# A change to a kernel

A Trainium2 kernel in raw Bass. Each change is traced through the code before it is run; then its result is given, and at the end why.

## The kernel

This version passes the check below. Parts that the changes do not touch are left out, as marked.

~~~python
import concourse.bass as bass
from concourse import mybir
from contextlib import ExitStack
F32 = mybir.dt.float32
I32 = mybir.dt.int32
BF16 = mybir.dt.bfloat16
F16 = mybir.dt.float16
ALU = mybir.AluOpType
ACT = mybir.ActivationFunctionType
AX_X = mybir.AxisListType.X
D = 128
MUL = 32
TILE = 128
TPC = 4
CH = TILE * TPC
LN_EPS = 1e-5
# ... lines 17 to 23 left out
PROJ, ROW2, ROW2_P, ROW2_X, ROW2_D = D + 16, 272, 8, 136, 264
class Chunk:
    def __init__(self, i, slot, turn, ring):
        self.i, self.slot, self.turn, self.ring = i, slot, turn, ring
    def has(self, back):
        return not isinstance(self.i, int) or self.i >= back
    def count(self, back=0):
        return self.i + (1 - back)
    def slot_used(self):
        return not isinstance(self.turn, int) or self.turn > 0
    def landed(self, amount, back=0):
        return (self.turn + (1 - back)) * amount
def run_chunks(eng, n, ring, lags, body, base=0):
    deep = max(lags)
    before = base // ring
# ... lines 39 to 52 left out
def hold(eng, w):
    eng.sem_inc(w["held"], 1)
class Phase:
    def __init__(self, nc, ctx, tag):
        self.nc, self.ctx, self.tag, self.taken = nc, ctx, tag, []
    def sb(self, name, shape, dt=F32):
        return self.ctx.enter_context(self.nc.sbuf_tensor(f"{self.tag}_{name}", shape, dt))
    def ps(self, name, shape=(128, 512), dt=F32):
        return self.ctx.enter_context(self.nc.psum_tensor(f"{self.tag}_{name}", list(shape), dt))
    def sem(self, name):
        s = self.nc.alloc_semaphore(f"{self.tag}_{name}")
        self.taken.append(s)
        return s
    def sems(self, name, n):
        return [self.sem(f"{name}{k}") for k in range(n)]
# ... lines 68 to 71 left out
def tiles(t):
    return t.rearrange("p (t c) -> p t c", t=TPC)
def ln_stats(nc, y, stats, mv, tiles_of=range(TPC), at=0):
    for t in tiles_of:
        nc.vector.bn_stats(stats[:, at + t, :], y[:, t, :])
def ln_aggregate(nc, stats, mv, n):
    last = None
    for t in range(n):
        last = nc.vector.bn_aggr(mv[:, t, :], stats[:, t, :])
    return last
def ln_rstd(nc, act, mv, rstd, eps):
    nc.scalar.activation(rstd, mv, ACT.Ln, bias=eps[:, 0:1])
    act.drain()
    return nc.scalar.activation(rstd, rstd, ACT.Exp, scale=-0.5)
def ln_twice_rstd(nc, act, var, rstd, w):
    nc.scalar.activation(rstd[:, 0, :], var, ACT.Ln, bias=w["eps"][:, 0:1])
    nc.scalar.activation(rstd[:, 1, :], var, ACT.Ln, bias=w["eps2"][:, 0:1], scale=1.0 + LN_EPS)
    act.drain()
    return nc.scalar.activation(rstd[:, :, :], rstd[:, :, :], ACT.Exp, scale=-0.5)
def ln_apply(nc, out, y, mv, rstd):
    last = None
    for t in range(TPC):
        last = nc.vector.tensor_scalar(out[:, t, :], y[:, t, :], mv[:, t, 0:1], rstd[:, t:t + 1],
                                       ALU.subtract, ALU.mult)
    return last
def transpose4(nc, out, rows, ident):
    last = None
    for t in range(TPC):
        last = nc.tensor.transpose(out[:, t * TILE:(t + 1) * TILE], rows[:, t, :], ident[:, :])
    return last
def spread(nc, out, cols, ident):
    last = None
    for t in range(TPC):
        last = nc.tensor.matmul(out[:, t * TILE:(t + 1) * TILE], cols[:, t:t + 1].to_broadcast([128, 128]),
                                ident[:, :], start=True, stop=True)
# ... lines 107 to 109 left out
def build_constants(nc, P, g, A):
# ... lines 111 to 136 left out
    with ExitStack() as ctx:
        Q = Phase(nc, ctx, "prep")
# ... lines 139 to 146 left out
        bias = Q.sb("bias", [3, 2, TPC, D])
# ... lines 148 to 153 left out
        zeroed, made, loaded, transposed, turned, combined, centred, flipped = (
            Q.sem(n) for n in ("zeroed", "made", "loaded", "transposed", "turned", "combined", "centred", "flipped"))
# ... lines 156 to 169 left out
                def load(dst, src):
                    sp.dma_start(dst, src, allow_slow_non_contiguous=True).then_inc(loaded, 16)
                    n_loads[0] += 1
# ... lines 173 to 320 left out
def build_isolated(nc, g, w, T, A):
    N = g.N
# ... lines 323 to 325 left out
    with ExitStack() as ctx:
        P = Phase(nc, ctx, "iso")
        R = 4
        x_in = P.sb("x_in", [128, R, TPC, D])
        xT, x2T = P.sb("xT", [128, 2, CH]), P.sb("x2T", [128, 2, CH])
        x1 = P.sb("x1", [128, R, TPC, D])
        row2 = P.sb("row2", [128, R, TPC, ROW2])
# ... lines 333 to 335 left out
        stats, mv = P.sb("stats", [128, 4, 6]), P.sb("mv", [128, TPC, 2])
        square = P.sb("square", [128, TPC])
        rstd = P.sb("rstd", [128, 2, TPC])
        shift = P.sb("shift", [128, TPC])
        ps_xT, ps_x2T = P.ps("ps_xT"), P.ps("ps_x2T")
# ... lines 341 to 354 stand in the diff
            return part.rearrange("(p t) c -> p t c", t=TPC)
        def pair(ps):
            return ps[:, :].rearrange("p (t c) -> p t c", t=TPC)
        def steps(cs):
            return next(c.i + k + 1 for c, k in zip(cs, LAGS) if c is not None)
        with nc.Block() as block:
            @block.sync
            def _(sp):
                def step(cs):
                    t0, x1c, w2 = cs
                    if t0 is not None:
                        if t0.has(R):
                            sp.wait_ge(pe_["xT"], t0.count(R))
                        sp.dma_start(x_in[:, t0.slot], rows(T.x, t0)).then_inc(x_loaded[t0.slot], 16)
                    def store(c, name, table, tile, sem):
                        sp.wait_ge(sem, c.count())
                        if isinstance(c.i, int) and c.i == n - 1:
                            sp.wait_ge(stored[name][(n - 2) % R], 16 * turns(n - 1, (n - 2) % R, R))
                        sp.dma_start(rows(table, c), tile).then_inc(stored[name][c.slot], 16)
                    if x1c is not None:
# ... lines 375 to 384 stand in the diff
            def _(pool):
                nc.gpsimd.memset(square[:, :], 1.0)
                nc.gpsimd.memset(rstd[:, :, :], 1.0)
                nc.gpsimd.memset(mv[:, :, :], 1.0)
                pool.drain()
# ... lines 390 to 419 stand in the diff
                def step(cs):
                    t0, z1, _, t2, w2 = cs
# ... lines 422 to 447 left out
            def _(act):
# ... lines 449 to 451 left out
                def step(cs):
                    t0, z1, _, t2, w2 = cs
# ... lines 454 to 458 left out
                    if w2 is not None:
                        act.wait_ge(pe_["w"], w2.count())
                        keep_projection(nc, row2[:, w2.slot], pair(ps_w)).then_inc(ac_["row"], 1)
                    if t2 is not None:
# ... lines 463 to 469 stand in the diff
                        last.then_inc(ac_["x2"], 1)
# ... lines 471 to 481 left out
                    act.wait_ge(ve_["stats"], steps(cs))
# ... lines 483 to 488 left out
            def _(dve):
                v = nc.vector
                dve.wait_ge(made, 1)
                def step(cs):
                    _, _, x1c, t2, _ = cs
# ... lines 494 to 525 left out
def project(nc, out, xT, w):
    for t in range(TPC):
        nc.tensor.matmul(out[:, t, 0:PROJ], xT[:, t * TILE:(t + 1) * TILE], w["W2x"][:, :], start=True, stop=False)
        last = nc.tensor.matmul(out[:, t, ROW2_P:ROW2_X], w["ones3"][:, :], w["bias2"][:, 0:D], start=False, stop=True)
    return last
# ... lines 531 to 533 left out
class Sizes:
    def __init__(self, N, E):
        self.N, self.E = N, E
        self.NQ = -(-N // 128)
        self.LE = 125
        self.GT = 4
        self.TT = E // self.LE
        assert E % self.LE == 0 and self.TT % (2 * self.GT) == 0
        self.ED = -(-E // CH) * CH
        self.EC = -(-2 * E // CH) * CH
class Tables:
    pass
def build_sort(nc, g, w, T, A):
    N, E, NQ, LE, GT, TT = g.N, g.E, g.NQ, g.LE, g.GT, g.TT
    GE = GT * LE
# ... lines 549 to 557 stand in the diff
        quot = P.sb("quot", [LE, 2 * TT])
# ... lines 559 to 561 left out
        earlier = P.sb("earlier", [LE, LE])
        below = P.sb("below", [128, 128])
# ... lines 564 to 570 stand in the diff
        oh_lane = P.sb("oh_lane", [LE, 4, 128], BF16)
        oh_quot = P.sb("oh_quot", [LE, 4, NQ], BF16)
        key_row = P.sb("key_row", [128, 2, GE], I32)
# ... lines 574 to 580 left out
        at_d = P.sb("at_d", [LE, 2, GT], I32)
        out_c = P.sb("out_c", [LE, 2, GT, 2], I32)
        out_d = P.sb("out_d", [LE, 2, GT, REC], I32)
# ... lines 584 to 590 stand in the diff
            P.sem(s) for s in ("oh_ready", "updated", "run_copied", "looked", "selected"))
        row_ready, row_used, rec_ready = P.sem("row_ready"), P.sem("row_used"), P.sem("rec_ready")
        keys_landed, attrs_landed, scattered = (P.sems(s, 2) for s in ("keys_landed", "attrs_landed", "scattered"))
        padded = P.sem("padded")
        A_keys = [A["dst"], A["src"]]
        def col(t, c):
            return t[:, c.i:c.i + 1] if isinstance(c.i, int) else t[:, bass.ds(c.i, 1)]
        def group(c):
            s = c.slot // GT
            return Chunk(c.turn * 2 + s, s, c.turn, 2)
        def seg(t, start, size):
            return t[start:start + size] if isinstance(start, int) else t[bass.ds(start, size)]
# ... lines 603 to 615 stand in the diff
                    n_pads += 1
                    at = 1 + used
# ... lines 618 to 622 left out
                def step(cs):
                    c = cs[0]
                    k = step.k
                    first = c.i - k * (TT // GT)
                    if not isinstance(first, int):
                        first = sp.snap(first)
# ... lines 629 to 633 left out
                    if k == 0:
# ... lines 635 to 637 left out
                        for lo, hi, name in ((W_SH, W_SH + N_SH, "edge_attr_4"), (W_LEN, W_LEN + N_LEN, "edge_attr_10")):
                            src = seg(A[name], start, GE)
# ... lines 640 to 666 left out
                def step(cs):
                    c = cs[0]
                    pool.wait_ge(rec_ready, c.count())
                    hold(pool, w)
                    for t in range(GT):
                        pool.indirect_dma_start(T.rec_c, bass.IndirectOffsetOnAxis(ap=at_c[:, c.slot, t:t + 1], axis=0),
                                                out_c[:, c.slot, t, :], None, bounds_check=bound_c, oob_is_err=False)\
                            .then_inc(scattered[c.slot], 16)
                        if step.k == 0:
                            pool.indirect_dma_start(T.rec_d, bass.IndirectOffsetOnAxis(ap=at_d[:, c.slot, t:t + 1], axis=0),
                                                    out_d[:, c.slot, t, :], None, bounds_check=bound_d, oob_is_err=False)\
                                .then_inc(scattered[c.slot], 16)
# ... lines 679 to 686 left out
                    def step(cs):
                        c = cs[0]
                        pe.wait_ge(oh1, c.count())
                        nc.tensor.matmul(ps_look[k][0][:, 0:NQ], oh_lane[:, c.slot % 4, :], oh_quot[:, c.slot % 4, :],
                                         start=isinstance(c.i, int) and c.i == k * TT,
                                         stop=isinstance(c.i, int) and c.i == k * TT + TT - 1).then_inc(hist_done, 1)
# ... lines 693 to 716 left out
            def _(act):
# ... lines 718 to 720 left out
                def step(cs):
                    c = cs[0]
                    if isinstance(c.i, int) and c.i == 2 * TT - 1:
                        return
                    act.wait_ge(updated, c.i + 2)
                    if c.has(1):
                        act.wait_ge(looked, c.count(1))
                    nc.scalar.activation(running[:, (c.slot + 1) % 2, :], ps_run[:, 0:NQ], ACT.Copy).then_inc(run_copied, 1)
                run_chunks(act, 2 * TT, RING, [0], step)
            @block.vector
# ... lines 731 to 737 stand in the diff
                dve.drain()
                v.tensor_copy(lane[:, :], part[:, :])
# ... lines 740 to 748 left out
                def step(cs):
                    if cs[0].has(4):
                        dve.wait_ge(hist_done, cs[0].count(4))
                    one_hots(cs[0], cs[0].slot % 4, oh1)
# ... lines 753 to 763 left out
                dve.drain()
# ... lines 765 to 771 stand in the diff
                        dve.drain()
# ... lines 773 to 797 left out
                        for i in range(2 if k == 0 else 1):
                            first = rank[:, c.slot % 2:c.slot % 2 + 1] if i == 0 else 0.0
# ... lines 800 to 834 left out
    RING = 8
    def __init__(self, P, nc, g, w, table, width, n, backwards):
        self.nc, self.g, self.w, self.table, self.width, self.n, self.back = nc, g, w, table, width, n, backwards
        R = self.RING
        self.rec = P.sb("rec", [128, R, TPC, width], I32)
        self.near = P.sb("near", [128, R, 2, TPC], I32)
        self.same = P.sb("same", [128, R, 2, TPC], BF16)
        self.inner = P.sb("inner", [128, R, TPC])
        self.row = P.sb("row", [128, R, TPC])
        self.to = P.sb("to", [128, R, TPC], I32)
        self.of = P.sb("of", [128, R, 2, TPC], I32)
        self.landed = P.sems("rec_landed", R)
        self.ready = P.sem("idx_ready")
# ... lines 848 to 852 left out
    def rows(self, t, start, off=0):
        part = t[start + off:start + off + CH] if isinstance(start, int) else t[bass.ds(start + off, CH)]
        return part
    def load(self, sp, c, start):
        R = self.rows
        with self.nc.allow_non_contiguous_dma(reason="one word per slot"):
            sp.dma_start(self.rec[:, c.slot], R(self.table, start, 1).rearrange("(t p) w -> p t w", p=128))\
              .then_inc(self.landed[c.slot], 16)
            for k in range(2):
                sp.dma_start(self.near[:, c.slot, k, :],
                             R(self.table, start, 2 * k)[:, 0].rearrange("(t p) -> p t", p=128))\
                  .then_inc(self.landed[c.slot], 16)
# ... lines 865 to 869 left out
        first, last = (1, 0) if self.back else (0, 1)
# ... lines 871 to 904 left out
    return t[:, 0:1] if S.back else t[:, CH - 1:CH]
# ... lines 906 to 982 stand in the diff
    with ExitStack() as ctx:
# ... lines 984 to 990 stand in the diff
        xsT = P.sb("xsT", [128, CH])
# ... lines 992 to 996 left out
        part = P.sb("part", [128, 3, CH])
# ... lines 998 to 1000 left out
        stats, mv = P.sb("stats", [128, 4, 6]), P.sb("mv", [128, 4, 2])
        rstd, shift = P.sb("rstd", [128, 4]), P.sb("shift", [128, 4])
        ps_w = [P.ps(f"ps{k}") for k in range(3)]
        ps_g1, ps_g2, ps_m, ps_o, ps_z = (P.ps("ps_" + k) for k in ("g1", "g2", "m", "o", "z"))
        pe_ = {k: P.sem("pe_" + k) for k in ("tr", "h", "m", "s", "g", "w", "o", "z")}
        ac_ = {k: P.sem("ac_" + k) for k in ("tr", "h", "m", "s", "rstd", "out")}
        ve_ = {k: P.sem("ve_" + k) for k in ("part", "msg", "agg", "y", "stats", "shift")}
        gathered, scattered, saved = P.sems("gathered", R), P.sems("scattered", R), P.sems("saved", R)
        with nc.Block() as block:
            @block.sync
            def _(sp):
                def step(cs):
# ... lines 1013 to 1024 left out
                    if c is not None:
                        start = S.start(sp, c)
                        sp.wait_ge(ac_["out"], c.count())
                        hold(sp, w)
# ... lines 1029 to 1035 stand in the diff
            def _(pool):
                bound = pool.to_reg(g.N - 1)
                def step(cs):
                    c = cs[0]
                    if c is not None:
                        pool.wait_ge(S.ready, c.count())
                        hold(pool, w)
                        S.gather(pool, c, 0, xs, T.x, bound, gathered)
                        S.gather(pool, c, 1, xd, T.x, bound, gathered)
                    c = cs[1]
                    if c is not None:
                        pool.wait_ge(ac_["out"], c.count())
                        hold(pool, w)
                        S.scatter(pool, c, out, T.x1, bound, scattered)
# ... lines 1050 to 1155 left out
            def _(dve):
                v = nc.vector
                def step(cs):
# ... lines 1159 to 1202 left out
                    if mix is not None:
# ... lines 1204 to 1207 left out
                        v.tensor_tensor(part[:, 2, :], ps_g2[:, :], sh[:, 0, :], ALU.mult).then_inc(ve_["part"], 1)
                    if f_y is not None:
# ... lines 1210 to 1216 stand in the diff
def apply_rows(nc, out, y, shift, rstd):
    last = None
    for t in range(TPC):
        last = nc.scalar.activation(out[:, t, :], y[:, t, :], ACT.Identity, bias=shift[:, t:t + 1],
                                    scale=rstd[:, t:t + 1])
    return last
def build_layer1(nc, g, w, T, A):
    n = g.ED // CH
    with ExitStack() as ctx:
# ... lines 1226 to 1232 stand in the diff
        x2T = P.sb("x2T", [128, 2, CH])
        xsT = P.sb("xsT", [128, CH])
# ... lines 1235 to 1241 left out
        stats, mv = P.sb("stats", [128, 4, 6]), P.sb("mv", [128, 4, 2])
        rstd, shift = P.sb("rstd", [128, 4]), P.sb("shift", [128, 4])
        ps = [P.ps(f"ps{k}") for k in range(4)]
        ps_x2T, ps_w = P.ps("ps_x2T"), P.ps("ps_w", (128, 2 * CH))
        projected = ps_w[:, :].rearrange("p (t c) -> p t c", t=TPC)
        pe_ = {k: P.sem("pe_" + k) for k in ("tr", "trd", "m", "z", "x2T", "w")}
        ac_ = {k: P.sem("ac_" + k) for k in ("tr", "trd", "m", "inv", "rstd", "out", "x2T", "row")}
        ve_ = {k: P.sem("ve_" + k) for k in ("sum", "mean", "y", "stats", "shift")}
        gathered, scattered, loaded = P.sems("gathered", R), P.sems("scattered", R), P.sems("loaded", R)
        with nc.Block() as block:
# ... lines 1252 to 1264 stand in the diff
                    hold(sp, w)
# ... lines 1266 to 1273 stand in the diff
                def step(cs):
                    c = cs[0]
                    if c is not None:
                        pool.wait_ge(S.ready, c.count())
                        hold(pool, w)
                        S.gather(pool, c, 0, xs, T.x1, bound, gathered)
                    c = cs[1]
                    if c is not None:
                        pool.wait_ge(ac_["row"], c.count())
                        hold(pool, w)
                        S.scatter(pool, c, out, T.row2, bound, scattered)
                run_chunks(pool, n, R, [0, 6], step)
                for s in range(R):
                    pool.wait_ge(scattered[s], 64 * turns(n, s, R))
            @block.tensor
            def _(pe):
# ... lines 1290 to 1300 stand in the diff
                            pe.wait_ge(ac_["tr"], a.count(1))
                        transpose4(nc, ps[0], xs[:, a.slot], w["ident"]).then_inc(pe_["tr"], 1)
                        if a.has(1):
                            pe.wait_ge(ac_["m"], a.count(1))
                        spread(nc, ps[2], S.same[:, a.slot, 0, :], w["identb"]).then_inc(pe_["m"], 1)
                        pe.wait_ge(loaded[a.slot], a.landed(16))
# ... lines 1307 to 1312 stand in the diff
                        if b.has(1):
                            pe.wait_ge(ve_["y"], b.count(1))
# ... lines 1315 to 1321 left out
                    if t2 is not None:
# ... lines 1323 to 1325 left out
                        transpose4(nc, ps_x2T, out[:, t2.slot, :, ROW2_X:ROW2_X + D], w["ident"]).then_inc(pe_["x2T"], 1)
                run_chunks(pe, n, R, [0, 1, 2, 3], step)
            @block.scalar
            def _(act):
# ... lines 1330 to 1336 stand in the diff
                            act.wait_ge(ve_["sum"], a.count(1))
                        ac(xsT[:, :], ps[0][:, :], ACT.Copy).then_inc(ac_["tr"], 1)
                        act.wait_ge(pe_["m"], a.count())
                        ac(mask[:, :], ps[2][:, :], ACT.Copy).then_inc(ac_["m"], 1)
# ... lines 1341 to 1356 left out
                    if d is not None:
                        act.wait_ge(pe_["x2T"], d.count())
                        if d.has(2):
                            act.wait_ge(pe_["w"], d.count(2))
                        ac(x2T[:, d.slot % 2, :], ps_x2T[:, :], ACT.Copy).then_inc(ac_["x2T"], 1)
# ... lines 1362 to 1383 stand in the diff
                            dve.wait_ge(ac_["out"], d.count(1))
# ... lines 1385 to 1392 stand in the diff
                        dve.wait_ge(ac_["tr"], a.count())
                        dve.wait_ge(ac_["m"], a.count())
                        scan(nc, S, degree[:, k, :], mask[:, :], ones[:, :],
                             None if first else edge_col(S, degree[:, 1 - k, :]), ALU.mult, ALU.add)
# ... lines 1397 to 1423 stand in the diff
    x34 = T.x34.rearrange("n k d -> n (k d)")
    halves = T.row2.rearrange("n (k c) -> (n k) c", k=2)
    HALF = ROW2 // 2
    IDX, SC, SEG, ROW, FIN = 0, 2, 3, 4, 5
    with ExitStack() as ctx:
        P = Phase(nc, ctx, "l2")
        S = Slots(P, nc, g, w, T.rec_c, 2, n, False)
        R = S.RING
# ... lines 1432 to 1452 left out
        stats, mv = P.sb("stats", [128, 4, 6]), P.sb("mv", [128, 4, 2])
        rstd, shift = P.sb("rstd", [128, 2, TPC]), P.sb("shift", [128, 2, TPC])
# ... lines 1455 to 1460 left out
        made = P.sem("made")
        pe_ = {k: P.sem("pe_" + k) for k in ("step", "value", "rows")}
        ac_ = {k: P.sem("ac_" + k) for k in ("spread", "exp", "share", "elu", "rstd", "out")}
        ve_ = {k: P.sem("ve_" + k) for k in ("score", "drop", "num", "top", "z", "y", "stats", "shift")}
# ... lines 1465 to 1468 left out
                def step(cs):
                    c = cs[0]
                    start = S.start(sp, c)
                    if c.slot_used():
                        sp.wait_ge(scattered[c.slot], c.landed(64, 1))
                    hold(sp, w)
                    S.load(sp, c, start)
# ... lines 1476 to 1684 left out
def build_layer3(nc, g, w, T, A):
    n = g.ED // CH
    x_rows = T.x34.rearrange("n k d -> (n k) d")
    IDX, PRE, TURN, REL, KVQ, SEG, ROW, FIN = range(8)
    with ExitStack() as ctx:
        P = Phase(nc, ctx, "l3")
        S = Slots(P, nc, g, w, T.rec_d, REC, n, False)
        R = S.RING
        xs, xd, out = (P.sb(k, [128, R, TPC, D]) for k in ("xs", "xd", "out"))
        xsT, xdT = P.sb("xsT", [128, 2, CH]), P.sb("xdT", [128, 4, CH])
        kind, dt = P.sb("kind", [128, 2, TPC]), P.sb("dt", [128, 2, TPC])
# ... lines 1696 to 1712 left out
        stats, mv = P.sb("stats", [128, 4, 6]), P.sb("mv", [128, 4, 2])
        rstd, shift = P.sb("rstd", [128, 4]), P.sb("shift", [128, 4])
        ps_q_xs, ps_v_xd, ps_pick_h, ps_den, ps_k_rel, ps_fresh, ps_step, ps_num = (
            P.ps("ps_" + k) for k in ("q_xs", "v_xd", "pick_h", "den", "k_rel", "fresh", "step", "num"))
        pe_ = {k: P.sem("pe_" + k) for k in ("step", "z", "kvq", "xs", "pick", "pick2", "xd", "h", "rel", "dw")}
        ac_ = {k: P.sem("ac_" + k) for k in ("out", "q", "exp", "xs", "pick", "pick2", "xd", "h", "rstd", "edw", "edt")}
        ve_ = {k: P.sem("ve_" + k) for k in ("shift", "pick", "pick2", "drop", "y", "qk", "num", "stats",
                                             "msg", "dt")}
        made = P.sem("made")
# ... lines 1722 to 1725 left out
                def step(cs):
                    c = cs[0]
                    start = S.start(sp, c)
                    if c.slot_used():
                        sp.wait_ge(ve_["y"], c.count(R))
                    hold(sp, w)
                    S.load(sp, c, start)
# ... lines 1733 to 2003 left out
def build_program(nc, A, stage="all"):
    g = Sizes(A["x"].shape[0], A["src"].shape[0])
    T = Tables()
    T.x = A["x"]
    def table(name, shape, dt=F32):
        return A[name] if name in A else nc.dram_tensor(name, shape, dt).ap()
    T.x1, T.row2, T.x1_slot = table("x1", [g.N, D]), table("row2", [g.N, ROW2]), table("x1_slot", [g.ED, D])
# ... lines 2011 to 2019 stand in the diff
        for s in order[:last]:
# ... lines 2021 to 2028 left out
def kernel(**inputs):
# ... lines 2030 to 2034 left out
    arrays, A = {}, {}
    for name in _INS:
        a = np.atleast_1d(np.ascontiguousarray(inputs[name]))
        arrays[name] = a
        A[name] = nc.dram_tensor(name, a.shape, _mybir.dt.from_np(a.dtype), kind="ExternalInput").ap()
    n, d = inputs["x"].shape
    A["x34"] = nc.dram_tensor("x34", [n, 2, d], _mybir.dt.float32, kind="ExternalOutput").ap()
# ... lines 2042 to 2044 left out
~~~

## The check

Each version is built for the chip and then run in the instruction-level simulator with its race detector on. The run must end, and the outputs must be finite and agree with the reference within bounds. A version can fail by a data race, a semaphore race, a deadlock, NaN or inf, wrong values, a read of memory that it has not written, or a refusal by the build. The simulator fills memory that was never written with NaN and refuses most reads of bytes that still belong to an earlier tile.

## Change 1, to the kernel above

~~~diff
--- before.py
+++ after.py
@@ -341,14 +341,12 @@
         ps_z = [P.ps(f"ps_z{k}", (128, 2 * CH)) for k in range(2)]
         ps_w = P.ps("ps_w", (128, 2 * CH))
         x_loaded = P.sems("x_loaded", R)
-        stored = {k: P.sems("stored_" + k, R) for k in ("x1", "row2", "x34")}
+        stored = {k: P.sems("stored_" + k, R) for k in ("x1", "row2")}
         pe_ = {k: P.sem("pe_" + k) for k in ("xT", "z", "x2T", "w")}
         ac_ = {k: P.sem("ac_" + k) for k in ("xT", "x2", "x2T", "row", "rstd")}
         ve_ = {k: P.sem("ve_" + k) for k in ("shift", "x1", "h", "stats")}
         made = P.sem("made")
-        GN = 8
-        edge_dst, edge_nv = P.sb("edge_dst", [g.LE, GN], I32), P.sb("edge_nv", [g.LE, GN])
-        dst_loaded, nv_fetched, nv_stored = P.sem("dst_loaded"), P.sem("nv_fetched"), P.sem("nv_stored")
+        dst_loaded, words_loaded, nv_fetched = P.sem("dst_loaded"), P.sem("words_loaded"), P.sem("nv_fetched")
         def rows(table, c):
             start = N - CH if isinstance(c.i, int) and c.i == n - 1 else c.i * CH
             part = table[start:start + CH] if isinstance(start, int) else table[bass.ds(start, CH)]
@@ -375,10 +373,8 @@
                         store(x1c, "x1", T.x1, x1[:, x1c.slot], ve_["x1"])
                     if w2 is not None:
                         store(w2, "row2", T.row2, row2[:, w2.slot], ac_["row"])
-                        store(w2, "x34", T.x34.rearrange("n k d -> n (k d)"),
-                              row2[:, w2.slot, :, ROW2_P:ROW2_D], ac_["row"])
                 run_chunks(sp, n, R, [T0, X1 + 2, W2 + 2], step)
-                for name in ("x1", "row2", "x34"):
+                for name in ("x1", "row2"):
                     for s in range(R):
                         sp.wait_ge(stored[name][s], 16 * turns(n, s, R))
             @block.gpsimd
@@ -390,30 +386,29 @@
                 nc.gpsimd.memset(shift[:, :], 0.0).then_inc(made, 1)
                 bound = pool.to_reg(N - 1)
                 node_vec = A["node_vec"].rearrange("(n a) -> n a", a=1)
-                def step(cs):
-                    c = cs[0]
-                    start = c.i * (GN * g.LE)
-                    if not isinstance(start, int):
-                        start = pool.snap(start)
-                    def edges(t):
-                        part = t[start:start + GN * g.LE] if isinstance(start, int) else t[bass.ds(start, GN * g.LE)]
-                        return part.rearrange("(j p) -> p j", p=g.LE)
-                    if c.has(1):
-                        pool.wait_ge(nv_stored, c.count(1) * 16)
+                def edges(t):
+                    return t.rearrange("(j p) -> p j", p=g.LE)
+                GN = 25
+                def part(k):
+                    return slice(k * GN, (k + 1) * GN)
+                with nc.allow_non_contiguous_dma(reason="one word per edge"):
+                    pool.dma_start(T.ends[:, 0, part(0)], edges(A["dst"])[:, part(0)]).then_inc(dst_loaded, 16)
+                    for k in range(g.TT // GN):
+                        pool.wait_ge(dst_loaded, 16 * (k + 1))
                         hold(pool, w)
-                    with nc.allow_non_contiguous_dma(reason="one word per edge"):
-                        pool.dma_start(edge_dst[:, :], edges(A["dst"])).then_inc(dst_loaded, 16)
-                        pool.wait_ge(dst_loaded, c.count() * 16)
-                        hold(pool, w)
-                        for j in range(GN):
-                            pool.indirect_dma_start(edge_nv[:, j:j + 1], None, node_vec,
-                                                    bass.IndirectOffsetOnAxis(ap=edge_dst[:, j:j + 1], axis=0),
+                        if k + 1 < g.TT // GN:
+                            pool.dma_start(T.ends[:, 0, part(k + 1)], edges(A["dst"])[:, part(k + 1)]).then_inc(dst_loaded, 16)
+                        for j in range(k * GN, (k + 1) * GN):
+                            pool.indirect_dma_start(T.nv[:, j:j + 1], None, node_vec,
+                                                    bass.IndirectOffsetOnAxis(ap=T.ends[:, 0, j:j + 1], axis=0),
                                                     bounds_check=bound, oob_is_err=False).then_inc(nv_fetched, 16)
-                        pool.wait_ge(nv_fetched, c.count() * (16 * GN))
-                        hold(pool, w)
-                        pool.dma_start(edges(T.nv_edge), edge_nv[:, :]).then_inc(nv_stored, 16)
-                run_chunks(pool, g.TT // GN, 1, [0], step)
-                pool.wait_ge(nv_stored, 16 * (g.TT // GN))
+                        if k > 0:
+                            pool.wait_ge(words_loaded, 16 * 3 * k)
+                            hold(pool, w)
+                        for word, name in ((T.ends[:, 1], "src"), (T.kind, "edge_type_64"), (T.ew, "edge_weight")):
+                            pool.dma_start(word[:, part(k)], edges(A[name])[:, part(k)]).then_inc(words_loaded, 16)
+                pool.wait_ge(nv_fetched, 16 * g.TT)
+                pool.wait_ge(words_loaded, 16 * 3 * (g.TT // GN))
             @block.tensor
             def _(pe):
                 mm = nc.tensor.matmul
@@ -463,7 +458,6 @@
                         act.wait_ge(ve_["shift"], t2.count())
                         if t2.slot_used():
                             act.wait_ge(stored["row2"][t2.slot], t2.landed(16, 1))
-                            act.wait_ge(stored["x34"][t2.slot], t2.landed(16, 1))
                         for t in range(TPC):
                             last = ac(row2[:, t2.slot, t, ROW2_X:ROW2_X + D], y2[:, t2.slot % 2, t, :], ACT.Identity,
                                       bias=shift[:, t:t + 1], scale=rstd[:, 1, t:t + 1])
@@ -549,9 +543,7 @@
     RING = 2 * GT
     with ExitStack() as ctx:
         P = Phase(nc, ctx, "sort")
-        ends = P.sb("ends", [LE, 2, TT], I32)
-        kind = P.sb("kind", [LE, TT], I32)
-        ew = P.sb("ew", [LE, TT])
+        ends, kind, ew, nv = T.ends, T.kind, T.ew, T.nv
         part = P.sb("part", [LE, 2 * TT], I32)
         key = P.sb("key", [LE, 2 * TT])
         lane = P.sb("lane", [LE, 2 * TT])
@@ -564,7 +556,6 @@
         zeros = P.sb("zeros", [128, NQ])
         hist = P.sb("hist", [128, 2, NQ])
         base = P.sb("base", [128, 2, NQ])
-        nv = P.sb("nv", [LE, TT])
         row_sum = P.sb("row_sum", [128, 2])
         row_pre = P.sb("row_pre", [128, 2])
         running = P.sb("running", [128, 2, NQ])
@@ -584,7 +575,7 @@
         pad = P.sb("pad", [128, REC], I32)
         ps_look = [[P.ps(f"look{k}{s}") for s in range(2)] for k in range(3)]
         ps_run = P.ps("run")
-        ends_loaded, words_loaded, made = P.sem("ends_loaded"), P.sem("words_loaded"), P.sem("made")
+        made = P.sem("made")
         oh1, hist_done = P.sem("oh1"), P.sem("hist_done")
         sums_ready, pre_done, base_ready = P.sem("sums_ready"), P.sem("pre_done"), P.sem("base_ready")
         oh_ready, updated, run_copied, looked, selected = (
@@ -603,13 +594,7 @@
         with nc.Block() as block:
             @block.sync
             def _(sp):
-                with nc.allow_non_contiguous_dma(reason="one word per edge"):
-                    for k in range(2):
-                        sp.dma_start(ends[:, k, :], A_keys[k].rearrange("(j p) -> p j", p=LE)).then_inc(ends_loaded, 16)
-                    sp.dma_start(kind[:, :], A["edge_type_64"].rearrange("(j p) -> p j", p=LE)).then_inc(words_loaded, 16)
-                    sp.dma_start(ew[:, :], A["edge_weight"].rearrange("(j p) -> p j", p=LE)).then_inc(words_loaded, 16)
-                    sp.dma_start(nv[:, :], T.nv_edge.rearrange("(j p) -> p j", p=LE)).then_inc(words_loaded, 16)
-                    sp.wait_ge(made, 1)
+                sp.wait_ge(made, 1)
                 n_pads = 0
                 for table, width, used, slots in ((T.rec_c, 2, 2 * E, g.EC), (T.rec_d, REC, E, g.ED)):
                     sp.dma_start(table[0:1, :], pad[0:1, 0:width]).then_inc(padded, 16)
@@ -731,7 +716,6 @@
             def _(dve):
                 v = nc.vector
                 dve.wait_ge(made, 1)
-                dve.wait_ge(ends_loaded, 16 * 2)
                 both = ends[:, :, :].rearrange("p k j -> p (k j)")
                 v.tensor_copy(key[:, :], both)
                 v.tensor_scalar(part[:, :], both, 127, None, ALU.bitwise_and)
@@ -765,7 +749,6 @@
                 v.tensor_tensor(base[:, :, :], base[:, :, :], hist[:, :, :], ALU.subtract)
                 dve.drain()
                 v.scalar_tensor_tensor(base[:, 0, :], base[:, 0, :], 1.0, base[:, 1, :], ALU.add, ALU.add).then_inc(base_ready, 1)
-                dve.wait_ge(words_loaded, 16 * 3)
                 for k in range(2):
                     def step(cs):
                         c = cs[0]
@@ -906,77 +889,85 @@
 def turns(n, slot, ring):
     return (n - slot + ring - 1) // ring
 class Finish:
-    EXP, RSTD, SAVE = 1, 3, 7
-    def __init__(self, P, nc, g, w, R, first, source, into, Y, SHIFT):
-        self.nc, self.g, self.w, self.R, self.first, self.source, self.into = nc, g, w, R, first, source, into
-        self.Y, self.SHIFT, self.APPLY = Y, SHIFT, 4
-        self.row = P.sb("f_row", [128, R, TPC, 2 * D])
-        self.low, self.y = P.sb("f_low", [128, 2, TPC, D]), P.sb("f_y", [128, 4, TPC, D])
-        self.stats, self.mv = P.sb("f_stats", [128, 4, 6]), P.sb("f_mv", [128, 2, TPC, 2])
-        self.rstd, self.shift = P.sb("f_rstd", [128, 4, 2, TPC]), P.sb("f_shift", [128, 2, 2, TPC])
+    EXP, Y, RSTD, APPLY, SAVE = 1, 2, 3, 4, 6
+    FT, RING = 8, 4
+    def __init__(self, P, nc, g, w, source, into):
+        self.nc, self.g, self.w, self.source, self.into = nc, g, w, source, into
+        FT, R = self.FT, self.RING
+        self.rows = FT * TILE
+        self.n = -(-g.N // self.rows)
+        self.row = P.sb("f_row", [128, R, FT, 2 * D])
+        self.low, self.y = P.sb("f_low", [128, 2, FT, D]), P.sb("f_y", [128, R, FT, D])
+        self.stats, self.mv = P.sb("f_stats", [128, FT, 6]), P.sb("f_mv", [128, R, FT, 2])
+        self.rstd = P.sb("f_rstd", [128, R, FT])
+        self.shift = P.sb("f_shift", [128, R, FT])
         self.loaded, self.stored = P.sems("f_loaded", R), P.sems("f_stored", R)
         self.exped, self.applied, self.rooted = (P.sem("f_" + k) for k in ("exped", "applied", "rooted"))
         self.read, self.measured, self.shifted = (P.sem("f_" + k) for k in ("read", "measured", "shifted"))
+    def quarter(self, c):
+        return Chunk(c.i, c.slot % self.RING, c.turn * 2 + c.slot // self.RING, self.RING)
     def part(self, table, tile, c):
-        at = (c.i + self.first) * CH
+        at = c.i * self.rows
         if isinstance(at, int):
-            k = min(TILE, (self.g.N - at) // TPC)
-            return table[at:at + k * TPC].rearrange("(p t) c -> p t c", t=TPC), tile[0:k]
-        return table[bass.ds(at, CH)].rearrange("(p t) c -> p t c", t=TPC), tile
+            k = min(TILE, (self.g.N - at) // self.FT)
+            return table[at:at + k * self.FT].rearrange("(p t) c -> p t c", t=self.FT), tile[0:k]
+        return table[bass.ds(at, self.rows)].rearrange("(p t) c -> p t c", t=self.FT), tile
     def load(self, sp, c):
+        c = self.quarter(c)
         if c.slot_used():
-            sp.wait_ge(self.stored[c.slot], c.landed(16, 1))
+            sp.wait_ge(self.read, c.count(self.RING))
         rows, tile = self.part(self.source, self.row[:, c.slot], c)
         sp.dma_start(tile, rows).then_inc(self.loaded[c.slot], 16)
     def write_back(self, sp, c):
+        c = self.quarter(c)
         sp.wait_ge(self.applied, c.count())
-        rows, tile = self.part(self.into, self.row[:, c.slot], c)
+        rows, tile = self.part(self.into, self.y[:, c.slot], c)
         sp.dma_start(rows, tile).then_inc(self.stored[c.slot], 16)
     def exp(self, act, c):
+        c = self.quarter(c)
         act.wait_ge(self.loaded[c.slot], c.landed(16))
         if c.has(2):
             act.wait_ge(self.read, c.count(2))
         self.nc.scalar.activation(self.low[:, c.slot % 2], self.row[:, c.slot, :, 0:D], ACT.Exp).then_inc(self.exped, 1)
     def add(self, dve, c):
+        c = self.quarter(c)
         dve.wait_ge(self.exped, c.count())
-        if c.has(4):
-            dve.wait_ge(self.applied, c.count(4))
-        self.nc.vector.scalar_tensor_tensor(self.y[:, c.slot % 4], self.row[:, c.slot, :, 0:D], 0.0,
+        if c.slot_used():
+            dve.wait_ge(self.stored[c.slot], c.landed(16, 1))
+        self.nc.vector.scalar_tensor_tensor(self.y[:, c.slot], self.row[:, c.slot, :, 0:D], 0.0,
                                             self.row[:, c.slot, :, D:2 * D], ALU.max, ALU.add)
     def add_low(self, dve, c):
-        y = self.y[:, c.slot % 4]
+        y = self.y[:, c.slot % self.RING]
         self.nc.vector.scalar_tensor_tensor(y, self.low[:, c.slot % 2], 1.0, y, ALU.min, ALU.add).then_inc(self.read, 1)
     def take_stats(self, dve, c):
-        for t in range(TPC):
-            self.nc.vector.bn_stats(self.stats[:, t, :], self.y[:, c.slot % 4, t, :])
+        for t in range(self.FT):
+            self.nc.vector.bn_stats(self.stats[:, t, :], self.y[:, c.slot % self.RING, t, :])
     def aggregate(self, dve, c):
-        for t in range(TPC):
-            last = self.nc.vector.bn_aggr(self.mv[:, c.slot % 2, t, :], self.stats[:, t, :])
+        for t in range(self.FT):
+            last = self.nc.vector.bn_aggr(self.mv[:, c.slot % self.RING, t, :], self.stats[:, t, :])
         last.then_inc(self.measured, 1)
     def root(self, act, c):
+        k = c.slot % self.RING
         act.wait_ge(self.measured, c.count())
-        ln_twice_rstd(self.nc, act, self.mv[:, c.slot % 2, :, 1], self.rstd[:, c.slot % 4], self.w).then_inc(self.rooted, 1)
+        self.nc.scalar.activation(self.rstd[:, k, :], self.mv[:, k, :, 1], ACT.Ln, bias=self.w["eps2"][:, 0:1],
+                                  scale=1.0 + LN_EPS)
+        act.drain()
+        self.nc.scalar.activation(self.rstd[:, k, :], self.rstd[:, k, :], ACT.Exp, scale=-0.5).then_inc(self.rooted, 1)
     def make_shift(self, dve, c):
+        k = c.slot % self.RING
         dve.wait_ge(self.rooted, c.count())
-        if c.has(2):
-            dve.wait_ge(self.applied, c.count(2))
-        k = c.slot % 2
-        for i in range(2):
-            last = self.nc.vector.scalar_tensor_tensor(self.shift[:, k, i, :], self.mv[:, k, :, 0], -1.0,
-                                                       self.rstd[:, c.slot % 4, i, :], ALU.mult, ALU.mult)
-        last.then_inc(self.shifted, 1)
+        self.nc.vector.scalar_tensor_tensor(self.shift[:, k, :], self.mv[:, k, :, 0], -1.0, self.rstd[:, k, :],
+                                            ALU.mult, ALU.mult).then_inc(self.shifted, 1)
     def apply(self, act, c):
+        k = c.slot % self.RING
         act.wait_ge(self.shifted, c.count())
-        k = c.slot % 2
-        for t in range(TPC):
-            for i in range(2):
-                last = self.nc.scalar.activation(self.row[:, c.slot, t, i * D:(i + 1) * D], self.y[:, c.slot % 4, t, :],
-                                                 ACT.Identity, bias=self.shift[:, k, i, t:t + 1],
-                                                 scale=self.rstd[:, c.slot % 4, i, t:t + 1])
+        for t in range(self.FT):
+            last = self.nc.scalar.activation(self.y[:, k, t, :], self.y[:, k, t, :], ACT.Identity,
+                                             bias=self.shift[:, k, t:t + 1], scale=self.rstd[:, k, t:t + 1])
         last.then_inc(self.applied, 1)
-    def done(self, sp, n):
-        for s in range(self.R):
-            sp.wait_ge(self.stored[s], 16 * turns(n, s, self.R))
+    def done(self, sp):
+        for s in range(self.RING):
+            sp.wait_ge(self.stored[s], 16 * turns(self.n, s, self.RING))
 def build_layer0(nc, g, w, T, A):
     n = g.ED // CH
     IDX, TURN, MIX, WGT, SUM, ROW, FIN, SAVE = 0, 2, 3, 4, 5, 6, 7, 8
@@ -984,7 +975,8 @@
         P = Phase(nc, ctx, "l0")
         S = Slots(P, nc, g, w, T.rec_d, REC, n, False)
         R = S.RING
-        F = Finish(P, nc, g, w, R, 0, T.x34.rearrange("n k d -> n (k d)"), T.x34.rearrange("n k d -> n (k d)"), 2, 4)
+        F = Finish(P, nc, g, w, T.row2[:, ROW2_P:ROW2_D], T.x34[:, 1, :])
+        assert F.n == n and R % F.RING == 0
         xs = P.sb("xs", [128, R, TPC, D])
         xd = P.sb("xd", [128, R, TPC, D])
         out = P.sb("out", [128, R, TPC, D])
@@ -1029,7 +1021,7 @@
                         sp.dma_start(S.rows(T.x1_slot, start).rearrange("(t p) c -> p t c", p=128), out[:, c.slot])\
                           .then_inc(saved[c.slot], 16)
                 run_chunks(sp, n, R, [IDX, SAVE, F.SAVE], step)
-                F.done(sp, n)
+                F.done(sp)
                 for s in range(R):
                     sp.wait_ge(saved[s], 16 * turns(n, s, R))
             @block.gpsimd
@@ -1210,7 +1202,7 @@
                         F.take_stats(dve, f_y)
                         dve.drain()
                         F.aggregate(dve, f_y)
-                run_chunks(dve, n, R, [IDX, MIX, WGT, SUM, ROW, FIN, F.Y, F.SHIFT], step)
+                run_chunks(dve, n, R, [IDX, MIX, WGT, SUM, ROW, FIN, F.Y, F.APPLY], step)
         end_phase(nc, P)
 def make_shift(nc, shift, mv, rstd):
     return nc.vector.scalar_tensor_tensor(shift[:, :], mv[:, :, 0], -1.0, rstd[:, :], ALU.mult, ALU.mult)
@@ -1226,7 +1218,6 @@
         P = Phase(nc, ctx, "l1")
         S = Slots(P, nc, g, w, T.rec_d, REC, n, False)
         R = S.RING
-        F = Finish(P, nc, g, w, R, n, T.x34.rearrange("n k d -> n (k d)"), T.x34.rearrange("n k d -> n (k d)"), 4, 6)
         xs = P.sb("xs", [128, R, TPC, D])
         xd = P.sb("xd", [128, R, TPC, D])
         out = P.sb("out", [128, R, TPC, ROW2])
@@ -1252,13 +1243,7 @@
             @block.sync
             def _(sp):
                 def step(cs):
-                    if cs[0] is not None:
-                        F.load(sp, cs[0])
-                    if cs[1] is not None:
-                        F.write_back(sp, cs[1])
                     c = cs[0]
-                    if c is None:
-                        return
                     start = S.start(sp, c)
                     if c.slot_used():
                         sp.wait_ge(scattered[c.slot], c.landed(64, 1))
@@ -1266,8 +1251,7 @@
                     S.load(sp, c, start)
                     sp.dma_start(xd[:, c.slot], S.rows(T.x1_slot, start).rearrange("(t p) c -> p t c", p=128))\
                       .then_inc(loaded[c.slot], 16)
-                run_chunks(sp, n, R, [0, F.SAVE], step)
-                F.done(sp, n)
+                run_chunks(sp, n, R, [0], step)
             @block.gpsimd
             def _(pool):
                 bound = pool.to_reg(g.N - 1)
@@ -1290,11 +1274,6 @@
                 mm = nc.tensor.matmul
                 def step(cs):
                     a, b, t2, w2 = cs
-                    if w2 is not None:
-                        pe.wait_ge(ac_["x2T"], w2.count())
-                        if w2.has(1):
-                            pe.wait_ge(ac_["row"], w2.count(1))
-                        project(nc, projected, x2T[:, w2.slot % 2, :], w).then_inc(pe_["w"], 1)
                     if a is not None:
                         pe.wait_ge(gathered[a.slot], a.landed(64))
                         if a.has(1):
@@ -1307,6 +1286,11 @@
                         if a.has(1):
                             pe.wait_ge(ac_["trd"], a.count(1))
                         transpose4(nc, ps[1], xd[:, a.slot], w["ident"]).then_inc(pe_["trd"], 1)
+                    if w2 is not None:
+                        pe.wait_ge(ac_["x2T"], w2.count())
+                        if w2.has(1):
+                            pe.wait_ge(ac_["row"], w2.count(1))
+                        project(nc, projected, x2T[:, w2.slot % 2, :], w).then_inc(pe_["w"], 1)
                     if b is not None:
                         pe.wait_ge(ve_["mean"], b.count())
                         pe.wait_ge(ac_["trd"], b.count())
@@ -1330,7 +1314,7 @@
                 nc.scalar.preload_act_table_set(ACT_SET)
                 ac = nc.scalar.activation
                 def step(cs):
-                    a, b, d, w2, f_exp, f_root, f_apply = cs
+                    a, b, d, w2 = cs
                     if a is not None:
                         act.wait_ge(pe_["tr"], a.count())
                         if a.has(1):
@@ -1362,22 +1346,14 @@
                     if w2 is not None:
                         act.wait_ge(pe_["w"], w2.count())
                         keep_projection(nc, out[:, w2.slot], projected).then_inc(ac_["row"], 1)
-                    if f_root is not None:
-                        F.root(act, f_root)
-                    if f_exp is not None:
-                        F.exp(act, f_exp)
-                    if f_apply is not None:
-                        F.apply(act, f_apply)
-                run_chunks(act, n, R, [0, 1, 2, 3, F.EXP, F.RSTD, F.APPLY], step)
+                run_chunks(act, n, R, [0, 1, 2, 3], step)
             @block.vector
             def _(dve):
                 v = nc.vector
                 v.memset(ones[:, :], 1.0)
                 def step(cs):
-                    m, a, b, d, f_y, f_shift = cs
+                    m, a, b, d = cs
                     dve.drain()
-                    if f_shift is not None:
-                        F.make_shift(dve, f_shift)
                     if d is not None:
                         dve.wait_ge(ac_["rstd"], d.count())
                         if d.has(1):
@@ -1385,8 +1361,6 @@
                         make_shift(nc, shift, mv, rstd).then_inc(ve_["shift"], 1)
                     if m is not None:
                         S.index(dve, m)
-                    if f_y is not None:
-                        F.add(dve, f_y)
                     if a is not None:
                         k = a.slot % 2
                         first = isinstance(a.i, int) and a.i == 0
@@ -1397,27 +1371,21 @@
                         scan(nc, S, sums[:, k, :], mask[:, :], xsT[:, :],
                              None if first else edge_col(S, sums[:, 1 - k, :]), ALU.mult, ALU.add)\
                             .then_inc(ve_["sum"], 1)
-                    dve.drain()
-                    if f_y is not None:
-                        F.add_low(dve, f_y)
-                        dve.drain()
-                        F.take_stats(dve, f_y)
-                        dve.drain()
-                        F.aggregate(dve, f_y)
+                    if b is not None:
+                        dve.wait_ge(pe_["z"], b.count())
+                        v.scalar_tensor_tensor(y[:, b.slot % 2], tiles(ps[3][:, :]), 0.0, xd[:, b.slot], ALU.max, ALU.add)\
+                            .then_inc(ve_["y"], 1)
+                        dve.drain()
+                        ln_stats(nc, y[:, b.slot % 2], stats, mv)
+                        dve.drain()
+                        ln_aggregate(nc, stats, mv, TPC).then_inc(ve_["stats"], 1)
                     if a is not None:
+                        dve.drain()
                         dve.wait_ge(ac_["inv"], a.count())
                         if a.has(2):
                             dve.wait_ge(pe_["z"], a.count(2))
                         v.tensor_tensor(mean[:, k, :], sums[:, k, :], inv[:, :], ALU.mult).then_inc(ve_["mean"], 1)
-                    if b is not None:
-                        dve.wait_ge(pe_["z"], b.count())
-                        v.scalar_tensor_tensor(y[:, b.slot % 2], tiles(ps[3][:, :]), 0.0, xd[:, b.slot], ALU.max, ALU.add)\
-                            .then_inc(ve_["y"], 1)
-                        dve.drain()
-                        ln_stats(nc, y[:, b.slot % 2], stats, mv)
-                        dve.drain()
-                        ln_aggregate(nc, stats, mv, TPC).then_inc(ve_["stats"], 1)
-                run_chunks(dve, n, R, [0, 2, 3, 4, F.Y, F.SHIFT], step)
+                run_chunks(dve, n, R, [0, 2, 3, 4], step)
         end_phase(nc, P)
 def build_layer2(nc, g, w, T, A):
     n = g.EC // CH
@@ -2011,9 +1979,10 @@
     T.x34 = A["x34"]
     T.rec_c = table("rec_c", [g.EC + 2, 2], I32)
     T.rec_d = table("rec_d", [g.ED + 2, REC], I32)
-    T.nv_edge = table("nv_edge", [g.E])
     with ExitStack() as ctx:
         P = Phase(nc, ctx, "w")
+        T.ends, T.kind = P.sb("ends", [g.LE, 2, g.TT], I32), P.sb("kind", [g.LE, g.TT], I32)
+        T.ew, T.nv = P.sb("ew", [g.LE, g.TT]), P.sb("nv", [g.LE, g.TT])
         w = build_constants(nc, P, g, A)
         order = ["iso", "sort", "l0", "l1", "l2", "l3"]
         last = len(order) if stage == "all" else order.index(stage) + 1
~~~

### Trace

**Step 1. The hunks in order.**
- iso setup: `stored` loses "x34"; `edge_dst`, `edge_nv` and `nv_stored` go; `words_loaded` arrives.
- iso sync: the x34 store and its final wait go.
- iso gpsimd: the chunked loop becomes an unrolled loop of `GN = 25` columns into `T.ends`, `T.nv`, `T.kind`, `T.ew`.
- iso scalar: the wait on `stored["x34"]` goes.
- sort: local tiles become the T tiles; five loads and the waits on `ends_loaded` and `words_loaded` go.
- `Finish`: 8 rows per partition, own ring of 4, result in place in `y`, one normalised output instead of two.
- l0: F reads `T.row2[:, ROW2_P:ROW2_D]` and writes `T.x34[:, 1, :]`; save lag 6.
- l1: F is removed; PE's `w2` moves after `a`; the vector engine's `b` moves ahead of the mean.
- build_program: the four T tiles join phase w; `nv_edge` goes.

**Step 2. Semaphores of the iso loads.** Can `wait_ge(dst_loaded, 16 * (k + 1))` be met by a later DMA's partial increments? At k=0 one DMA is issued and 16 awaited; the second is issued only after that wait. At k=1, two are issued and 32 awaited. The last trip issues no further one. For words, k=1 waits 48 with three DMAs issued, k=2 waits 96 with six. Each wait equals everything issued on its semaphore by then. `nv_fetched` is only awaited at its total. The write to columns of part(k+1) and the indirect reads of part(k) touch different bytes.

**Step 3. Does 25 divide TT?** The printed assert gives only `TT % 8 == 0`. If 25 did not divide it, `nv_fetched` would stop below `16 * g.TT` and Pool would hang. E is not printed. The new `assert F.n == n` needs ceil(N/1024) = ceil(E/512). N=50000, E=25000 would give 49 and 49, TT=200 and eight parts. Those numbers are an example, not a fact of the code, so a risk remains.

**Step 4. Descriptors on Pool.** Each word load has 125 × 25 = 3125 single-element runs. Outstanding at once are about three word parts, one dst part and 25 fetches, roughly 1000 per engine on average. Debugging Trainium Hangs in the Trainium skill names carveout overflow as a hang, but gives no count for this queue. The wait on the previous words before the next three limits the backlog; no printed line shows a limit being crossed.

**Step 5. Sort without its waits.** Who writes `ends`, `kind`, `ew`, `nv` before sort's first read? Pool does in iso, and it ends on `wait_ge(nv_fetched, 16 * g.TT)` and `wait_ge(words_loaded, 16 * 3 * (g.TT // GN))`. The block and phase then end before sort begins. Shapes and dtypes match the old local tiles, and `sp.wait_ge(made, 1)` remains for the pads.

**Step 6. Chunk arithmetic of `quarter`.** Chunk 0: slot 0, turn 0. Chunk 5 (slot 5, turn 0 of 8): slot 1, turn 1. Chunk 13 (slot 5, turn 1): slot 1, turn 3, and 13 = 3·4+1. `R % F.RING == 0` is asserted. The methods without `quarter` use `c.slot % self.RING`, the same slot. With the example size, chunk 48 starts at row 49152, leaving 848 rows, so k=106 partitions; the rest hold an older chunk's finite data and are not stored. Whether the last chunk is a Python integer rests on `run_chunks`, partly left out.

**Step 7. Buffers in `Finish`.**
- `row`: load of c waits `read` for c-4. `add_low` increments it after `add`, and `add` waited on `exped`, so both readers are finished, given a drain between `add` and `add_low` in l0's left-out lines.
- `low`: `exp` waits `read` of c-2.
- `y`: `add` waits `stored[c.slot]` at turn·16, so chunk 4 waits 16 on slot 0, chunk 8 waits 32.
- `mv`: `aggregate(c)` runs at step c+2; `make_shift(c-4)` ran at step c after `rooted(c-4)`, and the `dve.drain()` right before `aggregate` completes it, so both readers are past.
- `rstd`: `root(c)` waits `measured(c)`, later than `make_shift(c-4)` on the vector engine and later than `add(c)`, whose wait for the store of c-4 comes after `applied` of c-4.

**Step 8. The removed wait on `applied` in `make_shift`.** Can shift slot k be overwritten while `apply(c-4)` still reads it? `add(c)` waited on the store of c-4, and `write_back` waited `applied` of c-4. Both precede `make_shift(c)` on the vector queue. The slot is free by that chain.

**Step 9. Deadlock through the new store wait.** Vector step s adds chunk s-2 and waits for the store of s-6, issued at sync step s with lag 6. That waits `applied(s-6)`, ScalarE step s-2. Sync's load at step s waits `read(s-4)`, vector step s-2. ScalarE step s needs `read(s-3)` and `measured(s-3)`, vector step s-1, and `shifted(s-4)`, which vector step s issues. Every printed edge from sync to the vector engine goes back two steps, so no cycle shows. The order inside l0's left-out steps is unseen.

**Step 10. Values.** `row2` columns 8 to 264 are exactly what iso formerly copied into x34, and l1 alters row2 only in the later phase. The surviving activation uses `eps2` and `scale=1.0 + LN_EPS`, identical to former index 1. Half 0 of x34 is no longer filled for every node. l2 handles records for src and dst nodes, and l3 gathers from `x_rows`; nodes without edges need half 1 only. Whether half 0 is returned lies in the left-out end of `kernel`. This is the second open point.

**Step 11. l1 order.** With scalar chunk j, vector order is now sum(j), y(j-1), stats(j-1), mean(j). y(j-1) waits `pe_["z"]`, issued in PE step j after a(j) and projection(j-3); z needs mean(j-1), from the previous vector step. Projection(j-3) needs ScalarE's x2T(j-3) and row(j-4), both from step j-1. `make_shift` comes first in the next step, so ScalarE's out(j-1) is served once mean(j) has its `inv`. Sum to mean is separated by `dve.drain()` at the head of the second `a` block, also when b is None, and `k` is still bound. The single `mv` is protected because `make_shift(j-2)` waited rstd earlier in that step, and the `dve.drain()` calls in the `b` block complete its own read of `mv` before `ln_aggregate`; `y` slot reuse is covered by `ac_["out"]` at count(1). Sync's step with lag 0 alone needs no None test.

**Step 12. Space and operands.** F's main tiles are 32768 + 8192 + 16384 bytes against 32768 + 4096 + 8192 before: 12288 more in l0, plus 20 bytes per TT column for the persistent tiles. The printed l0 tiles and F come to near 115 KB; the total cannot be formed. New activations have per-partition bias and scale from SBUF, and `y` in place element by element. The DRAM slices keep contiguous runs of 256 and 128 floats.

**Step 13. Weighing.** No printed line yields a race, a short count or a wrong value. The riskiest new access is `add` overwriting `y` while its store may be reading, closed by `dve.wait_ge(self.stored[c.slot], c.landed(16, 1))`. The residual risks are 25 against TT, half 0 of x34, and space. The forecast is a pass.

Verdict before the run: it passes the check (chance of passing: 77 in 100).

### Result

The version produced NaN or inf.

~~~text
NonfiniteError: x34 has 11264 nan elements, 68.75% of the runs that the gather moves
~~~

## Trying a fix

The message gives 11264 NaN elements as 68.75% of one gather: 16384 elements, or 128 rows of 128, so 88 whole rows are NaN. The printed gather source of that width over `x34` is `x_rows` in `build_layer3`. With Step 3's example E=25000, `g.ED` is 25088 and leaves exactly 88 pad slots; likely these pads name a node without edges. Every row of half 1 is stored, so the rows must lie in half 0. The change set this off by passing `T.x34[:, 1, :]` to `Finish` after removing iso's `x34` store; Step 10 wrongly held half 1 sufficient. A repair must write half 0 before layer 3. Since the pad index is unprinted, `write_back` storing `y` to both halves covers every row.

~~~diff
--- before.py
+++ after.py
@@ -922,6 +922,7 @@
         c = self.quarter(c)
         sp.wait_ge(self.applied, c.count())
-        rows, tile = self.part(self.into, self.y[:, c.slot], c)
-        sp.dma_start(rows, tile).then_inc(self.stored[c.slot], 16)
+        for half in range(2):
+            rows, tile = self.part(self.into[:, half, :], self.y[:, c.slot], c)
+            sp.dma_start(rows, tile).then_inc(self.stored[c.slot], 16)
     def exp(self, act, c):
         c = self.quarter(c)
@@ -934,5 +935,5 @@
         dve.wait_ge(self.exped, c.count())
         if c.slot_used():
-            dve.wait_ge(self.stored[c.slot], c.landed(16, 1))
+            dve.wait_ge(self.stored[c.slot], c.landed(32, 1))
         self.nc.vector.scalar_tensor_tensor(self.y[:, c.slot], self.row[:, c.slot, :, 0:D], 0.0,
                                             self.row[:, c.slot, :, D:2 * D], ALU.max, ALU.add)
@@ -968,5 +969,5 @@
     def done(self, sp):
         for s in range(self.RING):
-            sp.wait_ge(self.stored[s], 16 * turns(self.n, s, self.RING))
+            sp.wait_ge(self.stored[s], 32 * turns(self.n, s, self.RING))
 def build_layer0(nc, g, w, T, A):
     n = g.ED // CH
@@ -976,5 +977,5 @@
         S = Slots(P, nc, g, w, T.rec_d, REC, n, False)
         R = S.RING
-        F = Finish(P, nc, g, w, T.row2[:, ROW2_P:ROW2_D], T.x34[:, 1, :])
+        F = Finish(P, nc, g, w, T.row2[:, ROW2_P:ROW2_D], T.x34)
         assert F.n == n and R % F.RING == 0
         xs = P.sb("xs", [128, R, TPC, D])
~~~

Both halves of every row become finite in l0, before any later phase reads them. Two stores per chunk raise `stored` by 32, and both waits now ask for 32 per turn, which is everything issued on that slot. No tile grows. Half 0 receives the twice-normalised row, close to the once-normalised one. A second fault in the left-out lines of l3 remains possible, but the single message fits unwritten half-0 rows well. Chance of passing: 88 in 100.

The patched version passed the check.

The run confirms that storing `y` to both halves removes the NaN; it was not run on a chip. The patch cures the fault but gives up one saving: half 0 is stored again for all nodes, now in l0 alone and with the twice-normalised row. The other saving, one normalised result in place of two, stays. That pad slots name a node without edges is a guess at left-out lines, which the pass does not prove. The lines that gather from `x_rows` are left out too, so layer 3 as the reader is inferred. Whether filling fewer rows, or changing the rows that the pads name, would do was not tried, so the "must" in the try was too strong.

## Why change 1 failed

The deciding rule is that every byte that a gather moves out of a table that is not a kernel input needs a writer first. It comes from the check, which fills never-written memory with NaN; the missing writer comes from the code.

Before the change two things protected half 0. The iso phase stored `row2[:, w2.slot, :, ROW2_P:ROW2_D]` over both halves, and the former `Finish` put normalised values in both, the remainder in layer 1.

On a chip the gather would take whatever DRAM held; whether that reaches a returned value is not shown, since the reads may be of padding slots only (not run).

The trace in hindsight. Step 10 went wrong. It saw that "Half 0 of x34 is no longer filled for every node" and then stated "nodes without edges need half 1 only", which no printed line supports. It left open only whether half 0 is returned, and not whether a gather reads it.

Three printed lines called for that second question. `A["x34"]` is declared `[n, 2, d]` with `kind="ExternalOutput"`. Layer 2 opens with `x34 = T.x34.rearrange("n k d -> n (k d)")`, a view spanning both halves. Layer 3 uses `T.x34.rearrange("n k d -> (n k) d")`, in which half-0 rows can be addressed. Looking for a writer of half 0 would have found no printed one before layer 2 that covers nodes without edges.

Step 13 carried the slip on: it listed half 0 as a residual risk but still forecast a pass and named the overwriting of `y` as the riskiest access. The recounts of semaphores and ring slots in steps 2, 6, 7 and 9 hold for the version they trace; in the patched version `stored` counts 32 per turn.

To carry over. When a change narrows a store from a whole DRAM table to a slice, or deletes the store that filled it, list every later view and gather of that table and name the surviving writer of each part that they may read. Do not assume that a part is unused while a view spans it.
